# A change to a kernel

A Trainium2 kernel in Tile for eight cores. Each change is traced through the code before it is run; then its result is given, and at the end why.

## The inputs

From the reference program:

~~~python
kernel_name = 'mk_prb_d1_jaxref_r8_fd708a'
_drawn_inputs = setup_float32
def setup_float32(seed: int=0):
    np.random.seed(seed)
    _w = jnp.asarray
    def _L0_attn_setup():
        import jax, jax.numpy as jnp
        import numpy as np
        N_HEADS = 16
        LOCAL_WINDOW = 64
        ROPE_BASE = 10000.0
        def _rotate_half(x):
            x1 = x[..., 0::2]
            x2 = x[..., 1::2]
            return jnp.stack((-x2, x1), axis=-1).reshape(x.shape)
        def _rope_cache(T, hd, dtype):
            half = hd // 2
            inv_freq = 1.0 / ROPE_BASE ** (jnp.arange(half, dtype=dtype) / half)
            t = jnp.arange(T, dtype=dtype)
            freqs = t[:, None] * inv_freq[None, :]
            cos = jnp.repeat(jnp.cos(freqs), 2, axis=-1)
            sin = jnp.repeat(jnp.sin(freqs), 2, axis=-1)
            return (cos, sin)
        key = jax.random.key(0)
        k1, k2, k3, k4 = jax.random.split(key, 4)
        B, T, C = (2, 256, 128)
        x = jax.random.normal(k1, (B, T, C), dtype=jnp.float32)
        Wqkv = jax.random.normal(k2, (3 * C, C), dtype=jnp.float32) * 0.02
        Wproj = jax.random.normal(k3, (C, C), dtype=jnp.float32) * 0.02
        bproj = jax.random.normal(k4, (C,), dtype=jnp.float32) * 0.02
        return {'x': x, 'Wqkv': Wqkv, 'Wproj': Wproj, 'bproj': bproj}
    _L0_attn_in = _L0_attn_setup()
    def _L0_ffn_setup():
        import jax, jax.numpy as jnp
        import numpy as np
        NUM_EXPERTS = 8
        TOP_K = 2
        D = 128
        H = 4 * D
        B, S = (4, 256)
        key = jax.random.key(0)
        ks = jax.random.split(key, 8)
        s = 0.02
        return {'x': jax.random.normal(ks[0], (B, S, D), dtype=jnp.float32), 'gate_w': jax.random.normal(ks[1], (NUM_EXPERTS, D), dtype=jnp.float32) * s, 'gate_b': jnp.zeros((NUM_EXPERTS,), dtype=jnp.float32), 'w1': jax.random.normal(ks[2], (NUM_EXPERTS, D, H), dtype=jnp.float32) * s, 'b1': jnp.zeros((NUM_EXPERTS, H), dtype=jnp.float32), 'w2': jax.random.normal(ks[3], (NUM_EXPERTS, H, D), dtype=jnp.float32) * s, 'b2': jnp.zeros((NUM_EXPERTS, D), dtype=jnp.float32)}
    _L0_ffn_in = _L0_ffn_setup()
    _d = {'L0_attn_x': _L0_attn_in['x'], 'L0_attn_Wqkv': _L0_attn_in['Wqkv'], 'L0_attn_Wproj': _L0_attn_in['Wproj'], 'L0_attn_bproj': _L0_attn_in['bproj'], 'L0_ffn_gate_w': _L0_ffn_in['gate_w'], 'L0_ffn_gate_b': _L0_ffn_in['gate_b'], 'L0_ffn_w1': _L0_ffn_in['w1'], 'L0_ffn_b1': _L0_ffn_in['b1'], 'L0_ffn_w2': _L0_ffn_in['w2'], 'L0_ffn_b2': _L0_ffn_in['b2']}
    _x0 = _d['L0_attn_x']
    _d['L0_attn_x'] = jax.random.normal(jax.random.fold_in(jax.random.key(0), 1), (32, 256, 128), dtype=_x0.dtype)
    del _x0
    return _d
def setup_float32(seed=0):
    import zlib
    import numpy as np
    out = dict(_drawn_inputs(seed))
    spreads = {'L0_ffn_gate_b': (0.0, 0.1), 'L0_ffn_b1': (0.0, 0.48), 'L0_ffn_b2': (0.0, 0.1)}
    factors = {'L0_attn_Wqkv': 6.39, 'L0_attn_Wproj': 6.27, 'L0_attn_bproj': 2.773}
    for name, (base, spread) in spreads.items():
        noise = np.random.default_rng([zlib.crc32(name.encode()), seed]).standard_normal(out[name].shape)
        drawn = base * np.exp(spread * noise) if base else spread * noise
        out[name] = jnp.asarray(drawn.astype(out[name].dtype))
    for name, factor in factors.items():
        out[name] = (out[name] * factor).astype(out[name].dtype)
    return out
def setup_inputs():
    return {k: jnp.asarray(v).astype(jnp.bfloat16) for k, v in setup_float32(0).items()}
~~~

## The kernel

This version passes the check below.

~~~python
import numpy as np
import ml_dtypes
import concourse.bass as bass
from concourse import mybir
F32 = mybir.dt.float32
BF = mybir.dt.bfloat16
U32 = mybir.dt.uint32
ACT = mybir.ActivationFunctionType
OP = mybir.AluOpType
AX = mybir.AxisListType
NB = 4
T = 256
C = 128
TOK = NB * T
E = 8
NEG = -1e30
PE_T = mybir.EngineType.PE
def input_shard_spec():
    return {"L0_attn_x": (("core_a", "core_b", "hbm"), None, None)}
def _constants():
    p = np.arange(128)
    ident = np.eye(128)
    R = np.zeros((128, 128))
    for i in range(64):
        R[2 * i, 2 * i + 1] = -1.0
        R[2 * i + 1, 2 * i] = 1.0
    ca = np.concatenate([ident, R.T], 1).astype(ml_dtypes.bfloat16)
    bdones = (np.arange(32)[None, :] // 8 == (p // 32)[:, None]).astype(float)
    q = np.arange(96)
    k = (p % 32)[:, None]
    pat = np.where((q[None] >= k) & (q[None] <= k + 64), 0.0, NEG)
    dt = np.concatenate([pat[:, :32], pat[:, 64:]], 1)
    hsel = (p[:, None] // 8 == np.arange(32)[None, :] % 16).astype(float)
    cb = np.concatenate([bdones, hsel, dt, dt, pat[:, :32], pat[:, :32]], 1).astype(ml_dtypes.bfloat16)
    hmc = np.concatenate([np.diag(((p // 8) % 4 == c).astype(float)) for c in range(4)], 1).astype(ml_dtypes.bfloat16)
    half = 4
    inv = 1.0 / 10000.0 ** (np.arange(half) / half)
    fr = np.arange(T)[:, None] * inv[None]
    cosT = np.tile(np.repeat(np.cos(fr), 2, -1).T, (16, 1))
    sinT = np.tile(np.repeat(np.sin(fr), 2, -1).T, (16, 1))
    cs = np.concatenate([cosT, sinT], 1).astype(np.float32)
    hm = ((p[:, None] // 8) % 4 == np.arange(4)[None]).astype(float)
    m0 = (p[:, None] != 0).astype(float)
    io = np.tile(np.arange(8.0), 8)[None].repeat(128, 0)
    cf = np.concatenate([hm, m0, 1 - m0, np.full((128, 1), 1e-5), io, p[:, None] // 8 == np.arange(16)[None]], 1).astype(np.float32)
    qq, kk = np.arange(T).reshape(2, 128).T[:, :, None], np.arange(T)[None, None]
    mq = np.where((kk <= qq) & (qq - kk <= 64), 0.0, NEG).reshape(128, 2 * T).astype(ml_dtypes.bfloat16)
    return ca, cb, cs, cf, hmc, mq
def kernel(tc, ins, outs):
    nc = tc.nc
    consts = [(nc.inline_tensor(a, n), a) for a, n in zip(_constants(), ("c_a", "c_b", "c_s", "c_f", "c_h", "c_q"))]
    zeros = nc.inline_tensor(np.zeros((E, 512), ml_dtypes.bfloat16), "c_z")
    out = outs[0]
    x, wqkv, wproj, bproj = (ins["L0_attn_" + n] for n in ("x", "Wqkv", "Wproj", "bproj"))
    gw, gb, w1, b1, w2, b2 = (ins["L0_ffn_" + n] for n in ("gate_w", "gate_b", "w1", "b1", "w2", "b2"))
    from contextlib import ExitStack
    with ExitStack() as st:
        sb = st.enter_context(tc.sbuf_pool(name="sb", bufs=1))
        wk = st.enter_context(tc.sbuf_pool(name="wk", bufs=3))
        ps = st.enter_context(tc.psum_pool(name="ps", bufs=2))
        nc.scalar.preload_act_table_set("natural_log_exp_and_others")
        ca, cb, cs, cf, hm, mq = (sb.tile(list(a.shape), BF if a.dtype != np.float32 else F32, name=n)
                          for (_, a), n in zip(consts, ("ca", "cb", "cs", "cf", "hm", "mq")))
        xs = sb.tile([128, NB, 2, C], BF, name="xs")
        wq = sb.tile([128, 3, C], BF, name="wq")
        wp = sb.tile([128, C], BF, name="wp")
        b2p = sb.tile([128, C], BF, name="b2p")
        nc.gpsimd.memset(b2p[:], 0.0)
        gws = sb.tile([8, C], BF, name="gws")
        gbs = sb.tile([128, E], BF, name="gbs")
        w1r = sb.tile([128, E, 512], BF, name="w1r")
        w10 = sb.tile([128, E, 512], BF, name="w10")
        w1s = sb.tile([128, E, 512], BF, name="w1s")
        w2s = sb.tile([128, E, 4, C], BF, name="w2s")
        for b in range(2):
            nc.sync.dma_start(xs[:, 2 * b:2 * b + 2], x[2 * b:2 * b + 2].rearrange("b (p i) c -> p b i c", i=2))
            if b == 0:
                nc.sync.dma_start(ca[:], consts[0][0][:, :])
        nc.scalar.dma_start(wq[:], wqkv.rearrange("(s o) c -> o s c", s=3))
        nc.sync.dma_start(cf[:], consts[3][0][:, :])
        nc.sync.dma_start(cs[:], consts[2][0][:, :])
        nc.sync.dma_start(cb[:], consts[1][0][:, :])
        nc.scalar.dma_start(hm[:], consts[4][0][:, :])
        nc.gpsimd.dma_start(gws[:], gw[:, :])
        nc.gpsimd.dma_start(gbs[:], gb[:].partition_broadcast(128))
        nc.gpsimd.dma_start(wp[:], wproj[:, :])
        nc.gpsimd.dma_start(b2p[0:8, :], b2[:, :])
        nc.gpsimd.dma_start(b2p[8:9, :], bproj[:].unsqueeze(0))
        nc.sync.dma_start(w1r[1:128], w1.rearrange("e d h -> d e h")[1:128])
        nc.gpsimd.dma_start(w1r[0:1], b1[:, :].unsqueeze(0))
        nc.gpsimd.dma_start(w10[0:1], zeros[:, :].unsqueeze(0))
        nc.sync.dma_start(w10[1:128], w1[:, 0, :].partition_broadcast(127))
        nc.sync.dma_start(w2s[:], w2.rearrange("e (p ch) d -> p e ch d", ch=4))
        nc.gpsimd.dma_start(mq[:], consts[5][0][:, :])
        ident = ca[:, 0:128]
        bdones, hsel, mask = cb[:, 0:32], cb[:, 32:64], cb[:, 64:256]
        def bank(tag="ms", name="msb", shape=(128, 512), dt=F32):
            return ps.tile(list(shape), dt, tag=tag, name=name)
        mm = nc.tensor.matmul
        wqT = sb.tile([128, 2, 2, C], BF, name="wqT")
        wvT = sb.tile([128, 4, C], BF, name="wvT")
        def prep_qk():
            pw = bank()
            for s in range(2):
                mm(pw[:, s * 256:(s + 1) * 256], wq[:, s], ca[:], start=True, stop=True)
            nc.scalar.copy(wqT[:].rearrange("p s r o -> p (s r o)"), pw[:])
        def prep_v():
            pw = bank()
            mm(pw[:], wq[:, 2], hm[:], start=True, stop=True)
            nc.scalar.copy(wvT[:].rearrange("p s o -> p (s o)"), pw[:])
        eps = sb.tile([128, 1], F32, name="eps")
        nc.vector.memset(eps[:], 1e-5)
        warm = sb.tile([128, 512], BF, name="warm")
        nc.vector.memset(warm[:], 0.0)
        ones = sb.tile([128, 128], BF, name="ones")
        nc.vector.memset(ones[:], 1.0)
        m3 = sb.tile([128, NB, 3], F32, name="m3")
        mq2 = sb.tile([128, NB], F32, name="mq2")
        sqs = {}
        good = sb.tile([128, NB], BF, name="good")
        sca = sb.tile([128, NB], F32, name="sca")
        ng = sb.tile([1, 1], mybir.dt.int32, name="ng")
        st6 = sb.tile([128, 8, 6], F32, name="st6")
        mv = sb.tile([128, 8, 2], F32, name="mv")
        rstd = sb.tile([128, 8], F32, name="rstd")
        lv = sb.tile([128, 8], F32, name="lv")
        xn = sb.tile([128, 8, C], BF, name="xn")
        xnT = sb.tile([128, NB, 128, 2], BF, name="xnT")
        x1T = sb.tile([128, NB, 128, 2], BF, name="x1T")
        xnTf = xnT[:].rearrange("c b p i -> c (b p i)")
        x1Tf = x1T[:].rearrange("c b p i -> c (b p i)")
        qk2 = sb.tile([128, 2, TOK], BF, name="qk2")
        qT, kT = qk2[:, 0], qk2[:, 1]
        km = sb.tile([128, 32, 4, 32], BF, name="km")
        vbd = sb.tile([128, 32, C], BF, name="vbd")
        w9 = sb.tile([128, 8, 9], F32, name="w9")
        w9T = sb.tile([128, 8, 128], BF, name="w9T")
        w9b = sb.tile([128, 8, 128], BF, name="w9b")
        wpgT = sb.tile([128, C + E], BF, name="wpgT")
        wpT, gwT = wpgT[:, 0:C], wpgT[:, C:C + E]
        yT = sb.tile([128, TOK], BF, name="yT")
        acc = sb.tile([128, 8, C], F32, name="acc")
        def stats(b):
            for i in range(2):
                nc.vector.bn_stats(st6[:, 2 * b + i], xs[:, b, i])
        def norm(b):
            for t in (2 * b, 2 * b + 1):
                nc.vector.bn_aggr(mv[:, t], st6[:, t:t + 1])
            tt = slice(2 * b, 2 * b + 2)
            nc.scalar.activation(lv[:, tt], mv[:, tt, 1], ACT.Ln, bias=eps[:])
            nc.scalar.activation(rstd[:, tt], lv[:, tt], ACT.Exp, scale=-0.5)
        def apply(b):
            for i in range(2):
                t = 2 * b + i
                (nc.gpsimd if b == 1 else nc.vector).tensor_scalar(xn[:, t], xs[:, b, i], mv[:, t, 0:1], rstd[:, t:t + 1],
                                        op0=OP.subtract, op1=OP.mult)
        def transp(b):
            pt = bank("ms", "pt", (128, 2, 128), BF)
            for i in range(2):
                nc.tensor.transpose(pt[:, i], xn[:, 2 * b + i], ident)
            (nc.scalar.copy if b else nc.vector.tensor_copy)(xnT[:, b].rearrange("c p i -> c i p"), pt[:])
        def start(b):
            exp(b, 0, 0)
            if b == 1:
                apply(3)
            if b < NB - 1:
                qk(b + 1)
            S(b, 0, 1)
            exp(b, 0, 1)
        def qk(b):
            sl = slice(b * T, b * T + T)
            t0s = {}
            sqs[b] = wk.tile([128, 2, 256], BF, name="sq", bufs=2)
            for s in (1, 0):
                if b == 0:
                    p0 = bank("sc", "psc", (128, 2, 512))[:, 0].rearrange("p (r t) -> p r t", r=2)
                else:
                    p0 = bank("ms", "p0", (128, 2, 256))
                for r in range(2):
                    mm(p0[:, r], wqT[:, s, r], xnTf[:, sl], start=True, stop=True)
                t0s[s] = wk.tile([128, 2, 256], BF, name="t0", bufs=4)
                nc.vector.tensor_tensor(t0s[s][:], p0[:, :], cs[:].rearrange("p (r t) -> p r t", r=2), op=OP.mult)
                if b < 2:
                    nc.scalar.activation(sqs[b][:, s], p0[:, 0], ACT.Square)
            nc.vector.tensor_tensor(kT[:, sl], t0s[1][:, 0], t0s[1][:, 1], op=OP.add)
            nc.vector.tensor_tensor(qT[:, sl], t0s[0][:, 0], t0s[0][:, 1], op=OP.add)
            if b > 1:
                nc.gpsimd.tensor_tensor(sqs[b][:], qk2[:, :, sl], qk2[:, :, sl], op=OP.mult)
            for c in range(4):
                o, kv = km[:, 8 * b:8 * b + 8, c], kT[:, sl].rearrange("p (k j) -> p k j", j=32)
                if b == 0 and c > 1:
                    nc.scalar.mul(o, kv, cf[:, c:c + 1])
                else:
                    (nc.gpsimd if b == 1 and c > 1 else nc.vector).tensor_scalar(o, kv, cf[:, c:c + 1], None, op0=OP.mult)
        def ones_row(b):
            sl = slice(b * T, b * T + T)
            nc.gpsimd.tensor_scalar(x1Tf[:, sl], xnTf[:, sl], cf[:, 4:5], cf[:, 5:6], op0=OP.mult, op1=OP.add)
        def sub_w1(es):
            for e in es:
                nc.gpsimd.tensor_tensor(w1s[:, e], w1r[:, e], w10[:, e], op=OP.subtract)
        def values(b):
            for j in range(2):
                pv = bank("ms", "pv")
                for kk in range(4):
                    kb = 8 * b + 4 * j + kk
                    for c in range(4):
                        mm(pv[32 * c:32 * c + 32, 128 * kk:128 * kk + 128], xnTf[:, 32 * kb:32 * kb + 32], wvT[:, c],
                           start=True, stop=True, skip_group_check=True)
                kb = 8 * b + 4 * j
                (nc.vector.tensor_copy if b and j else nc.scalar.copy)(vbd[:, kb:kb + 4].rearrange("p k o -> p (k o)"), pv[:])
        def prep_w():
            pw = gdt[:, 320:456]
            mm(pw[:, 0:128], wp[:], ident, start=True, stop=True)
            mm(pw[:, 128:136], gws[:], ca[0:8, 0:8], start=True, stop=True)
            nc.scalar.copy(wpgT[:], pw)
        def gates():
            g8 = sb.tile([128, 8, E], F32, name="g8")
            pg = bank()
            for t in range(8):
                mm(pg[:, 8 * t:8 * t + 8], xnT[:, t // 2, :, t % 2], gwT, start=True, stop=True)
            nc.vector.tensor_tensor(g8[:], pg[:, 0:64].rearrange("p (t e) -> p t e", e=E),
                                    gbs[:].unsqueeze(1).to_broadcast([128, 8, E]), op=OP.add)
            m8 = sb.tile([128, 8, 8], F32, name="m8")
            i8 = sb.tile([128, 8, 8], U32, name="i8")
            for t in range(8):
                nc.vector.max(m8[:, t], g8[:, t])
            for t in range(8):
                nc.vector.max_index(i8[:, t], m8[:, t], g8[:, t])
            i2 = sb.tile([128, 2, 8], F32, name="i2")
            dd = sb.tile([128, 8], F32, name="dd")
            ed = sb.tile([128, 8], F32, name="ed")
            nc.vector.tensor_tensor(dd[:], m8[:, :, 1], m8[:, :, 0], op=OP.subtract)
            nc.vector.tensor_copy(i2[:], i8[:, :, 0:2].rearrange("p t k -> p k t"))
            return i2, dd, ed
        def gate_weights(i2, ed):
            ww = sb.tile([128, 2, 8], F32, name="ww")
            den2 = sb.tile([128, 8], F32, name="den2")
            nc.vector.tensor_scalar(den2[:], ed[:], 1.0, None, op0=OP.add)
            nc.vector.reciprocal(ww[:, 0], den2[:])
            nc.vector.tensor_tensor(ww[:, 1], ww[:, 0], ed[:], op=OP.mult)
            io8 = cf[:, 7:71].rearrange("p (t e) -> p t e", e=8)
            eq = [sb.tile([128, 8, E], F32, name=f"eq{k}") for k in range(2)]
            for k in range(2):
                nc.vector.tensor_tensor(eq[k][:], io8, i2[:, k].unsqueeze(2).to_broadcast([128, 8, E]), op=OP.is_equal)
                nc.gpsimd.tensor_tensor(eq[k][:], eq[k][:], ww[:, k].unsqueeze(2).to_broadcast([128, 8, E]), op=OP.mult)
            nc.gpsimd.tensor_tensor(w9[:, :, 0:8], eq[0][:], eq[1][:], op=OP.add)
            nc.gpsimd.tensor_copy(w9b[:, :, 0:8], w9[:, :, 0:8])
        def gates_T():
            pwt = bank("ms", "pwt", (128, 8, 128), BF)
            for t in range(8):
                nc.tensor.transpose(pwt[:, t], w9b[:, t], ident)
            nc.vector.tensor_copy(w9T[:], pwt[:])
        scale = float(1.0 / np.sqrt(8.0))
        nosync = mybir.DependencyInfo(mybir.DependencyClass.NoSync, mybir.DependencyReason.DATA)
        def geom(hf):
            wd = [min(96, T - 32 * (4 * hf + kk)) for kk in range(4)]
            return wd, [sum(wd[:kk]) for kk in range(4)], sum(wd)
        Ps, scs, rds = {}, {}, {}
        pb = ExitStack()
        psb = pb.enter_context(tc.psum_pool(name="pb", bufs=1))
        av1 = psb.tile([128, 512], F32, name="av1")
        gdt = psb.tile([128, 512], F32, name="gdt")
        def busy(n, t=av1):
            for _ in range(n):
                mm(t[:], warm[:, 0:128], warm[:], start=True, stop=True, skip_group_check=True)
        def S(b, hf, gp, before_exp=None):
            wd, of, W = geom(hf)
            if gp == 0:
                Ps[b, hf] = wk.tile([128, 4, 384], BF, name="P")
            P = Ps[b, hf]
            sc = bank("sc", "sc", (128, 2, 512))
            rows = [slice(32 * (2 * gp + gl), 32 * (2 * gp + gl) + 32) for gl in range(2)]
            for kk in range(4):
                t0 = b * T + 32 * (4 * hf + kk)
                for gl, gr in enumerate(rows):
                    mm(sc[:, gl, of[kk]:of[kk] + wd[kk]], km[gr, t0 // 32].rearrange("p c j -> p (c j)"), qT[gr, t0:t0 + wd[kk]],
                       start=(kk == 0), stop=False, skip_group_check=True)
            for gl in range(2):
                o = sc[:, gl, 0:W].rearrange("p (a u w) -> p a u w", u=3, w=32)[:, :, 0::2]
                m = (mask[:, 0:64].rearrange("p (u w) -> p u w", w=32).unsqueeze(1).to_broadcast([128, 4, 2, 32]) if hf == 0
                     else mask.rearrange("p (a u w) -> p a u w", u=2, w=32))
                mm(o, ident, m, start=False, stop=True, skip_group_check=True)
            scs[b, hf, gp] = sc
            if before_exp:
                before_exp(b)
            if b == 0 or hf == 1:
                exp(b, hf, gp)
        def exp(b, hf, gp):
            P, sc, W = Ps[b, hf], scs[b, hf, gp], geom(hf)[2]
            nc.scalar.activation(P[:, 2 * gp:2 * gp + 2, 0:W], sc[:, :, 0:W], ACT.Exp, scale=sca[:, b:b + 1])
        def attend(b, hf, P, av):
            wd, of, W = geom(hf)
            for kk in range(4):
                kb = 4 * hf + kk
                num = []
                for nd in range(2):
                    for g in range(4):
                        gr = slice(32 * g, 32 * g + 32)
                        rhs = P[:, g, of[kk]:of[kk] + wd[kk]]
                        o = av[gr, 256 * nd + 32 * kb:256 * nd + 32 * kb + wd[kk]]
                        if nd == 0:
                            num.append(mm(o, vbd[:, b * 8 + kb, gr], rhs, start=(kb == 0), stop=(kb == 7), skip_group_check=True))
                        else:
                            d = mm(o, bdones, rhs, start=False, stop=(kb == 7), skip_group_check=True)
                            if kb == 0:
                                tc.add_manual_dep(d.ins, num[g].ins.name, nosync, reason="bank bits")
        def finish_attention(b, av):
            rd = wk.tile([128, T], F32, name="rd")
            if b == NB - 1:
                nc.vector.reciprocal(rd[:], av[:, 256:512])
            else:
                ld = wk.tile([128, T], F32, name="ld")
                nc.scalar.activation(ld[:], av[:, 256:512], ACT.Ln)
                nc.scalar.activation(rd[:], ld[:], ACT.Exp, scale=-1.0)
            rds[b] = rd, av
            if b == NB - 1:
                scale_y(b)
        def scale_y(b):
            rd, av = rds[b]
            nc.vector.tensor_tensor(yT[:, b * T:(b + 1) * T], av[:, 0:256], rd[:], op=OP.mult)
        def bound_heads(b):
            pg = gdt[:, 0:192].rearrange("p (a t) -> p a t", a=3)
            sq = sqs[b]
            for g in range(4):
                gr = slice(32 * g, 32 * g + 32)
                if g < 3:
                    mm(pg[gr, 0:2].rearrange("p a t -> p (a t)"), hsel, sq[:, 0, 64 * g:64 * g + 128], start=True, stop=True, skip_group_check=True)
                else:
                    for a in range(2):
                        mm(pg[gr, a], hsel, sq[:, 0, 192:256], start=True, stop=True, skip_group_check=True)
                mm(pg[gr, 2], hsel, sq[:, 1, 64 * g:64 * g + 64], start=True, stop=True, skip_group_check=True)
            nc.vector.tensor_reduce(m3[:, b], pg, axis=AX.X, op=OP.max)
            nc.vector.tensor_tensor(mq2[:, b:b + 1], m3[:, b, 0:1], m3[:, b, 1:2], op=OP.max)
            nc.vector.tensor_scalar(good[:, b:b + 1], m3[:, b, 2:3], mq2[:, b:b + 1], (83.0 / scale) ** 2, op0=OP.mult, op1=OP.is_le)
        def bound_flag(b):
            pg = gdt[:, 256:512]
            bs = range(NB) if b == NB - 1 else [b]
            for k in bs:
                mm(pg[:, 0:1], ones[:], good[:, k:k + 1], start=(k == bs[0]), stop=(k == bs[-1]))
            nc.vector.tensor_scalar(sca[:, b:b + 1], pg[:, 0:1], 128 * len(bs) - 0.5, scale, op0=OP.is_ge, op1=OP.mult)
            if b == NB - 1:
                nc.vector.tensor_copy(ng[:], pg[0:1, 0:1])
        def true_max_attention(nd):
            yacc = sb.tile([128, T], F32, name="yacc")
            vt = sb.tile([128, 2, C], BF, name="vt")
            kh = sb.tile([128, T], BF, name="kh")
            pq = sb.tile([128, T], F32, name="pq")
            pn = sb.tile([128, T], BF, name="pn")
            pT = sb.tile([128, 2, T], BF, name="pT")
            mx, nm, sm, rs, hs1 = (sb.tile([128, 1], F32, name=n) for n in ("mx", "nm", "sm", "rs", "hs1"))
            with tc.For_i(0, NB) as b:
                pv = bank("ms", "fv", (128, 2, C))
                for kt in range(2):
                    for c in range(4):
                        mm(pv[:, kt], xnTf[:, bass.ds(b * T + kt * 128, 128)], wvT[:, c], start=(c == 0), stop=(c == 3))
                nc.vector.tensor_copy(vt[:], pv[:])
                nc.vector.memset(yacc[:], 0.0)
                with tc.For_i(0, 16) as h:
                    nc.vector.tensor_copy(hs1[:], cf[:, bass.ds(71 + h, 1)])
                    nc.vector.tensor_scalar(kh[:], kT[:, bass.ds(b * T, T)], hs1[:], None, op0=OP.mult)
                    for qt in range(2):
                        sc = bank("ms", "fs", (128, T))
                        mm(sc[:], qT[:, bass.ds(b * T + qt * 128, 128)], kh[:], start=True, stop=False)
                        mm(sc[:], ident, mq[:, qt * T:(qt + 1) * T], start=False, stop=True)
                        nc.vector.tensor_reduce(mx[:], sc[:], axis=AX.X, op=OP.max)
                        nc.vector.tensor_scalar(nm[:], mx[:], -scale, None, op0=OP.mult)
                        nc.scalar.activation(pq[:], sc[:], ACT.Exp, scale=scale, bias=nm[:], accum_out=sm[:])
                        nc.vector.reciprocal(rs[:], sm[:])
                        nc.vector.tensor_scalar(pn[:], pq[:], rs[:], None, op0=OP.mult)
                        pt = bank("ms", "ft", (128, 2, 128), BF)
                        for kt in range(2):
                            nc.tensor.transpose(pt[:, kt], pn[:, kt * 128:(kt + 1) * 128], ident)
                        nc.vector.tensor_copy(pT[:, :, qt * 128:(qt + 1) * 128], pt[:])
                    po = bank("ms", "fo", (128, T))
                    for kt in range(2):
                        mm(po[:], vt[:, kt], pT[:, kt], start=(kt == 0), stop=(kt == 1))
                    nc.vector.scalar_tensor_tensor(yacc[:], po[:], hs1[:], yacc[:], op0=OP.mult, op1=OP.add)
                nc.vector.tensor_copy(yT[:, bass.ds(b * T, T)], yacc[:])
            nc.vector.tensor_copy(nd[:, 0:256], yT[:, (NB - 1) * T:])
            nc.vector.memset(nd[:, 256:512], 1.0)
        st.enter_context(tc.manual_schedule(engines={mybir.EngineType.Pool, mybir.EngineType.PE}))
        def A(b, hf):
            av = gdt if b == NB - 1 else av1
            attend(b, hf, Ps[b, hf], av)
            if hf == 1 and b < NB - 1:
                finish_attention(b, av)
        dve = ExitStack()
        dve.enter_context(tc.manual_schedule(engines={mybir.EngineType.DVE}))
        busy(7)
        stats(0)
        norm(0)
        stats(1)
        apply(0)
        norm(1)
        prep_qk()
        transp(0)
        apply(1)
        nc.gpsimd.memset(w9b[:], 0.0)
        nc.gpsimd.memset(w9b[:, :, 8:9], 1.0)
        busy(1)
        qk(0)
        busy(3)
        transp(1)
        busy(1)
        bound_heads(0)
        prep_v()
        busy(1)
        S(0, 0, 0, bound_flag)
        stats(2)
        norm(2)
        qk(1)
        busy(1)
        S(0, 0, 1)
        apply(2)
        S(0, 1, 0)
        bound_heads(1)
        values(0)
        S(0, 1, 1)
        stats(3)
        norm(3)
        transp(2)
        S(1, 0, 0)
        bound_flag(1)
        A(0, 0)
        prep_w()
        start(1)
        act = ExitStack()
        for b in range(1, 4):
            if b == 3:
                dve.close()
                act.enter_context(tc.manual_schedule(engines={mybir.EngineType.Activation}))
                dve.enter_context(tc.manual_schedule(engines={mybir.EngineType.DVE}))
            A(b - 1, 1)
            if b == 3:
                ones_row(0)
                sub_w1(range(1, 3))
            S(b, 1, 0)
            if b == 3:
                nc.scalar.activation(ed[:], dd[:], ACT.Exp)
            scale_y(b - 1)
            values(b)
            S(b, 1, 1)
            if b < 3:
                bound_heads(b + 1)
                S(b + 1, 0, 0)
            if b == 1:
                transp(3)
                sub_w1(range(0, 1))
            if b < 3:
                bound_flag(b + 1)
                start(b + 1)
            if b == 2:
                i2, dd, ed = gates()
            A(b, 0)
        dve.close()
        gate_weights(i2, ed)
        safe = nc.values_load(ng[:], min_val=0, max_val=128 * NB)
        sub_w1(range(3, 8))
        for b in range(1, 4):
            ones_row(b)
        ob = sb.tile([128, NB, 2, C], BF, name="ob")
        ev = [sb.tile([128, 8, 256 if k < 3 else 128], BF, name=f"ev{k}") for k in range(5)]
        todo = [(b, None, e) for b in range(NB - 1) for e in range(E)]
        todo += [(NB - 1, i, e) for i in range(2) for e in range(E)]
        hss = {}
        def up(n):
            b, half, e = todo[n]
            w = 256 if half is None else 128
            rhs = x1T[:, b] if half is None else x1T[:, b, :, half]
            ph = psc.tile([128, 4, w], F32, tag="p3", name="ph") if n % 3 == 2 else ps.tile([128, 4, w], F32, tag="sc", name="ph", bufs=2)
            for ch in range(4):
                mm(ph[:, ch], w1s[:, e, ch::4], rhs, start=True, stop=True)
            return n, ph, w
        def gelu(n, ph, w):
            hss[n] = wk.tile([128, 4, w], BF, name="hs", bufs=4)
            nc.scalar.activation(hss[n][:], ph[:], ACT.Gelu)
        def down(n):
            b, half, e = todo[n]
            tiles = range(2) if half is None else [half]
            pd = bank("ms", "pd", (128, 2, 128))
            for i in tiles:
                for ch in range(4):
                    lhs = hss[n][:, ch].rearrange("h (p i) -> h p i", i=2)[:, :, i] if half is None else hss[n][:, ch]
                    mm(pd[:, i], lhs, w2s[:, e, ch], start=(ch == 0), stop=(ch == 3))
            for i in tiles:
                t = 2 * b + i
                src = xs[:, b, i] if e == 0 else acc[:, t]
                dst = ob[:, b, i] if e == E - 1 else acc[:, t]
                nc.vector.scalar_tensor_tensor(dst, pd[:, i], w9[:, t, e:e + 1], src, op0=OP.mult, op1=OP.add)
        def base(b, tiles):
            pb = bank("ms", "pb", (128, 2, 128))
            yv = yT[:, b * T:(b + 1) * T].rearrange("h (p i) -> h p i", i=2)
            for i in tiles:
                mm(pb[:, i], yv[:, :, i], wpT, start=True, stop=False)
                mm(pb[:, i], w9T[:, 2 * b + i], b2p[:], start=False, stop=True)
            ts, tt = slice(2 * b + tiles[0], 2 * b + tiles[-1] + 1), slice(tiles[0], tiles[-1] + 1)
            nc.vector.tensor_tensor(acc[:, ts], pb[:, tt], acc[:, ts], op=OP.add)
        pieces = [(b, slice(0, 2)) for b in range(NB - 1)] + [(NB - 1, slice(i, i + 1)) for i in range(2)]
        with tc.collective(replica_groups=[list(range(8))], shared_outs=[ev[b][:] for b in range(len(pieces))], sems=len(pieces)) as cc:
            first = [up(0)]
            A(3, 1)
            first.append(up(1))
            nd = sb.tile([128, 512], F32, name="nd")
            nc.vector.tensor_copy(nd[:], gdt[:])
            pb.close()
            psc = st.enter_context(tc.psum_pool(name="pc", bufs=1))
            with tc.If(safe != 128 * NB):
                true_max_attention(nd)
            for args in first:
                gelu(*args)
            act.close()
            finish_attention(NB - 1, nd)
            k = 0
            for n, (b, half, e) in enumerate(todo):
                if n + 2 < len(todo):
                    gelu(*up(n + 2))
                if n == 2:
                    gates_T()
                down(n)
                if e == 4:
                    base(b, [0, 1] if half is None else [half])
                if e == E - 1:
                    cc.remote_dma_broadcast_einops(ev[k][:], ob[:, b, pieces[k][1]].rearrange("p i c -> p (i c)"), remote_sem=cc.sems[k], repeat="R p f -> S p R f")
                    k += 1
            ov = out.rearrange("(r b) (p i) c -> b p r i c", b=NB, i=2)
            for k, (b, ts) in enumerate(pieces):
                cc.wait_inc(cc.sems[k], 16, acquire=[ev[k][:]])
                nc.sync.dma_start(ov[b][:, :, ts], ev[k][:].rearrange("p r (i c) -> p r i c", c=C))
~~~

## The check

Each version is built for the chip and then run in the instruction-level simulator with its race detector on. The run must end, and the outputs must be finite and agree with the reference within bounds. A version can fail by a data race, a semaphore race, a deadlock, NaN or inf, wrong values, a read of memory that it has not written, or a refusal by the build. The simulator fills memory that was never written with NaN and refuses most reads of bytes that still belong to an earlier tile. Tile gives a tile its slot at its first write; tiles of one tag take their slots in the order in which the code first writes them, while other ready work may be reordered; a deadlock over slots is found when the kernel is built.

## Change 1, to the kernel above

~~~diff
--- before.py
+++ after.py
@@ -306,9 +306,7 @@
                                 tc.add_manual_dep(d.ins, num[g].ins.name, nosync, reason="bank bits")
         def finish_attention(b, av):
             rd = wk.tile([128, T], F32, name="rd")
-            if b == NB - 1:
-                nc.vector.reciprocal(rd[:], av[:, 256:512])
-            else:
+            if b < NB - 1:
                 ld = wk.tile([128, T], F32, name="ld")
                 nc.scalar.activation(ld[:], av[:, 256:512], ACT.Ln)
                 nc.scalar.activation(rd[:], ld[:], ACT.Exp, scale=-1.0)
@@ -317,7 +315,9 @@
                 scale_y(b)
         def scale_y(b):
             rd, av = rds[b]
-            nc.vector.tensor_tensor(yT[:, b * T:(b + 1) * T], av[:, 0:256], rd[:], op=OP.mult)
+            last = b == NB - 1
+            (nc.gpsimd if last else nc.vector).tensor_tensor(yT[:, b * T:(b + 1) * T], av[:, 0:256], av[:, 256:512] if last else rd[:],
+                                    op=OP.divide if last else OP.mult)
         def bound_heads(b):
             pg = gdt[:, 0:192].rearrange("p (a t) -> p a t", a=3)
             sq = sqs[b]
~~~

### Trace

1. Hunk one, in `finish_attention`: for `b == NB - 1` the `nc.vector.reciprocal(rd[:], av[:, 256:512])` is gone; `rd` is still obtained by `wk.tile([128, T], F32, name="rd")` but for the last batch nothing writes it. Hunk two, in `scale_y`: for the last batch the product on `nc.vector` becomes a divide on `nc.gpsimd`, with inputs `av[:, 0:256]` and `av[:, 256:512]`, output `yT[:, 768:1024]`. Batches 0 to 2 keep `nc.vector`, `rd[:]` and `OP.mult`.

2. Which memory is `av` in when the last call runs? There are two candidates. `A(3, 1)` sets `av = gdt`, a PSUM tile from `psb`, and GpSimd has no path to PSUM. But `A` calls `finish_attention` only under `if hf == 1 and b < NB - 1`, so b = 3 is skipped there. The only last call is `finish_attention(NB - 1, nd)`, and `nd = sb.tile([128, 512], F32, name="nd")` is in SBUF. So `rds[3] = rd, nd`, and the GpSimd instruction has both inputs in SBUF and its output in `yT`, an SBUF tile. The PSUM rule is not touched.

3. Do batches 0 to 2 still go to VectorE? `scale_y(b - 1)` runs in the loop for b = 1, 2, 3, thus for 0, 1, 2; `last` is False, the engine is `nc.vector`, and `av1` in PSUM is read by VectorE with `rd` from SBUF. Unchanged.

4. Is `rd` unwritten and read? For b = 3 the expression `av[:, 256:512] if last else rd[:]` picks the first. The tile `rd` of the fourth call is never written and never read. A tile gets its slot at its first write, so this one takes none; tag "rd" has three slots, and the batches 0 to 2 writers use them. A tile without accessors has nothing to release and nothing waits on it. This closes.

5. Shapes and dtypes: `av[:, 0:256]` is [128, 256] F32, the divisor [128, 256] F32, the output [128, 256] bf16. All start at partition 0. `OP.divide` as a two-tensor ALU op on GpSimd: the kernel uses GpSimd `tensor_tensor` with `mult`, `add` and `subtract`, and fp32 inputs into a bf16 output appear at `nc.gpsimd.tensor_scalar(xn...)`. Whether divide is legal in `tensor_tensor` on Pool the Trainium skill does not say; it names a divide ALU op for the VectorE and speaks of the Q7 cores as running C++ loops. No printed rule refuses it.

6. Are values right? Column 256 + t holds the softmax denominator for query t, broadcast per head group by `bdones`; the numerator lies in 0:256. num / den equals num · (1/den), within rounding to bf16. In the fallback `true_max_attention(nd)` writes `nd[:, 0:256]` from `yT` and `nd[:, 256:512]` to 1.0, so the divide gives `yT` back. Is any denominator zero? The diagonal key is always in the window, and the bound on the scores keeps exp above zero; the earlier reciprocal needed the same.

7. Ordering. The writers of `nd` are `nc.vector.tensor_copy(nd[:], gdt[:])` and, inside the If, VectorE. The GpSimd read follows in program order and Tile tracks the dependency on tile `nd`, so a semaphore crosses engines. The reader of `yT[:, 768:1024]` is `base(3, [0])`, through PE, at e == 4 of the half tiles; this is a RAW from Pool to PE, tracked likewise. Earlier `yT` writes of batches 0 to 2 touch other columns.

8. Does manual Pool order block? `st.enter_context(tc.manual_schedule(engines={Pool, PE}))` keeps Pool in code order. Before the divide, Pool has `sub_w1(range(3, 8))` and `ones_row(1..3)`; after it the broadcasts of `cc.remote_dma_broadcast_einops`, the first of which needs `ob` of batch 0. The divide waits for `nd`, which needs `A(3, 1)` on PE. PE reaches `A(3, 1)` after `up(0)`, whose `w1s[:, 0]` and `x1T[:, 0]` are earlier Pool work. `up(1)` needs `w1s[:, 1]`, also earlier. No Pool instruction after the divide is needed before `nd` is filled, so no cycle arises.

9. Port sharing: a GpSimd read of SBUF can block against VectorE ops; that costs time only. Pool cores each own 16 partitions, and the divide reads the partitions its own core owns, so no cross-core staleness appears; `nd` comes from VectorE in any case.

10. `pb.close()` frees `gdt` before the divide, and `psc` reuses that space. The divide reads `nd`, not `gdt`, so no stale PSUM read occurs.

11. Weighing: no ordering, slot or value fault shows. The riskiest new access is the GpSimd read of `av`, closed by `nd = sb.tile([128, 512], F32, name="nd")`. What remains is whether the build accepts divide on Pool, on which nothing printed speaks against. The forecast is a pass.

Verdict before the run: it passes the check (chance of passing: 82 in 100).

### Result

The version was refused by the build.

~~~text
AssertionError: tensor_tensor on nc.gpsimd: divide with in0 dt.float32, in1 dt.float32 and out dt.bfloat16 has no Pool-engine datapath: with a floating-point out the Pool engine runs only pow, or add, subtract and mult on floating-point inputs (neuron-cc: NCC_IBIR766 "the Pool engine only supports pow/add/subtract/mult for float TensorTensor", or NCC_IXCG966 / NCC_IXCG083 when in0 is a 32- or 64-bit integer); use nc.vector.tensor_tensor
~~~

## Why change 1 failed

Another version passed the same check. Against the failing version:

~~~diff
--- before.py
+++ after.py
@@ -112,6 +112,8 @@
         nc.vector.memset(eps[:], 1e-5)
         warm = sb.tile([128, 512], BF, name="warm")
         nc.vector.memset(warm[:], 0.0)
+        neg1 = sb.tile([128, 1], F32, name="neg1")
+        nc.gpsimd.memset(neg1[:], -1.0)
         ones = sb.tile([128, 128], BF, name="ones")
         nc.vector.memset(ones[:], 1.0)
         m3 = sb.tile([128, NB, 3], F32, name="m3")
@@ -306,7 +308,9 @@
                                 tc.add_manual_dep(d.ins, num[g].ins.name, nosync, reason="bank bits")
         def finish_attention(b, av):
             rd = wk.tile([128, T], F32, name="rd")
-            if b < NB - 1:
+            if b == NB - 1:
+                nc.gpsimd.tensor_tensor(rd[:], av[:, 256:512], neg1[:].to_broadcast([128, T]), op=OP.pow)
+            else:
                 ld = wk.tile([128, T], F32, name="ld")
                 nc.scalar.activation(ld[:], av[:, 256:512], ACT.Ln)
                 nc.scalar.activation(rd[:], ld[:], ACT.Exp, scale=-1.0)
@@ -315,9 +319,8 @@
                 scale_y(b)
         def scale_y(b):
             rd, av = rds[b]
-            last = b == NB - 1
-            (nc.gpsimd if last else nc.vector).tensor_tensor(yT[:, b * T:(b + 1) * T], av[:, 0:256], av[:, 256:512] if last else rd[:],
-                                    op=OP.divide if last else OP.mult)
+            eng = nc.gpsimd if b == NB - 1 else nc.vector
+            eng.tensor_tensor(yT[:, b * T:(b + 1) * T], av[:, 0:256], rd[:], op=OP.mult)
         def bound_heads(b):
             pg = gdt[:, 0:192].rearrange("p (a t) -> p a t", a=3)
             sq = sqs[b]
~~~

The fault is the second hunk of change 1. For `b == NB - 1` the line `(nc.gpsimd if last else nc.vector).tensor_tensor(...)` issues `op=OP.divide` on GpSimd. Its inputs are `av[:, 0:256]` and `av[:, 256:512]` of `nd`, both F32, and its output is the bf16 slice `yT[:, 768:1024]`. That is the dtype triple in the message: in0 float32, in1 float32, out bfloat16.

The deciding rule comes from the message. With a floating-point output, a Pool `tensor_tensor` runs only `pow`, or `add`, `subtract` and `mult` on floating-point inputs. Divide is not in that set, so an assertion stops the build. The passing kernel issued this work on VectorE: `nc.vector.reciprocal(rd[:], av[:, 256:512])`, then `OP.mult`.

The repair's third hunk replaces the divide with `eng.tensor_tensor(..., rd[:], op=OP.mult)`. Its second hunk fills `rd` for the last batch with `OP.pow` of the denominators and `neg1`, and its first hunk sets `neg1` to -1.0. Both remaining Pool operations are in the permitted set and compute num · den^-1, so this cures the fault and does not merely silence the check.

On a chip. The build refuses this version, so no program exists and nothing reaches a chip.

The trace in hindsight. Step 5 went wrong. It raised the right question, then closed it with "No printed rule refuses it", treating the absence of a rule as permission. It also leaned on the divide ALU op that a skill page describes for VectorE, which says nothing about Pool. The printed kernel gave a warning: every `nc.gpsimd.tensor_tensor` in it uses `mult`, `add` or `subtract`, and divide appears nowhere on any engine. Step 5 listed those three operations without drawing the conclusion that divide was untested there. The exact permitted set appears only in the message, so only someone who already knew the builder's Pool rules could have named this refusal. Step 5's dtype precedent is also false: in `apply` the tensor input `xs` of that `nc.gpsimd.tensor_scalar` is bf16, and only its per-partition scalars `mv` and `rstd` are F32. Step 7 named one reader of `yT[:, 768:1024]` after the divide where there are two, `base(3, [0])` and `base(3, [1])`; this did not affect the result.

Step 11 repeated the error: it named the `av` read as the riskiest new access and left the opcode as a residue. Step 9's claim that each core reads the partitions it owns holds here because all operands start at partition 0.

To carry over. When an elementwise operation moves to GpSimd, check the opcode together with the input and output dtypes against what the Pool engine accepts: a floating-point-output `tensor_tensor` takes only pow, or add, subtract and mult on floating-point inputs.
